# A change to a kernel

A Trainium2 kernel in raw Bass. Each change is traced through the code before it is run; then its result is given, and at the end why.

## The inputs

From the reference program:

~~~python
kernel_name = 'mk_conv_seq_d4_conv_nhwc768_r2_fec910'
~~~

The reference program's inputs, by name, type and shape:

~~~text
x: float32 [2, 64, 64, 384]
L0_conv_w1: float32 [2, 8, 48, 48]
L0_conv_b1: float32 [2, 8, 48]
L0_conv_w2: float32 [2, 8, 48, 48]
L0_conv_b2: float32 [2, 8, 48]
L1_conv_w1: float32 [2, 8, 48, 48]
L1_conv_b1: float32 [2, 8, 48]
L1_conv_w2: float32 [2, 8, 48, 48]
L1_conv_b2: float32 [2, 8, 48]
L2_conv_w1: float32 [8, 48, 48, 2]
L2_conv_b1: float32 [8, 48, 2]
L2_conv_w2: float32 [8, 48, 48, 2]
L2_conv_b2: float32 [8, 48, 2]
L3_conv_w1: float32 [2, 8, 48, 48]
L3_conv_b1: float32 [2, 8, 48]
L3_conv_w2: float32 [2, 8, 48, 48]
L3_conv_b2: float32 [2, 8, 48]
~~~

## The kernel

This version passes the check below. Parts that the changes do not touch are left out, as marked.

~~~python
import numpy as np
B, H, W, C = 2, 64, 64, 384
NB = 8
BS = C // NB
P = 128
NT = C // P
HP = H // 2
KW = W // 2 + 1
Q = 64
TOK = H * W
BANK = 512
BANKS = 8
ONE = BS
HALF = 64
MROWS = HALF + BS
LAMBDA = 0.01
S1_GROUP = 3
S1_UNITS = -(-HP // S1_GROUP)
T_GROUP = BANK // P
T1_UNITS = -(-KW // T_GROUP)
M_GROUP = BANK // H
M_GROUPS = -(-KW // M_GROUP)
STEPS = NB // 2 * M_GROUPS
TB = BS // NT
INV_UNITS = Q * H // BANK
PAIRS = -(-KW // 2)
PREP_OPERANDS, PREP_STEPS = 10, 15
TAIL = 5 * INV_UNITS
def group(n, size, total):
    return n * size, min(size, total - n * size)
def forward_order():
    s1 = [[("S1", t, g) for g in range(S1_UNITS)] for t in range(NT)]
    t1 = [[("T1", t, g) for g in range(T1_UNITS)] for t in range(NT)]
    return s1[0] + s1[1] + t1[0] + s1[2] + t1[1] + t1[2]
def inverse_order():
    s5, t2, s6 = ([[(s, t, u) for u in range(INV_UNITS)] for t in range(NT)] for s in ("S5", "T2", "S6"))
    return s5[0] + s5[1] + t2[0] + s5[2] + t2[1] + s6[0] + t2[2] + s6[1] + s6[2]
def s2_units(n):
    return -(-group(n % M_GROUPS, M_GROUP, KW)[1] // T_GROUP)
def conv_order():
    mid = []
    for n in range(STEPS + 2):
        if n < STEPS:
            mid += [("S2", n, u) for u in range(s2_units(n))]
        for lag, s in ((1, "S3"), (2, "S4")):
            if 0 <= n - lag < STEPS:
                mid += [(s, n - lag, 0), (s, n - lag, 1)]
    return forward_order() + mid + inverse_order()
def hartley_order():
    def cols(m):
        return range(group(m, 2, KW)[1])
    mid = [("F2", 0, k) for k in cols(0)] + [("CF", 0)]
    for m in range(PAIRS):
        mid += [("TJ", m, 0), ("TJ", m, 1)]
        if m + 1 < PAIRS:
            mid += [("F2", m + 1, k) for k in cols(m + 1)]
        mid += [("H1", m, 0), ("H1", m, 1)]
        if m + 1 < PAIRS:
            mid += [("CF", m + 1)]
        mid += [("H2", m)]
        if m > 0:
            mid += [("CI", m - 1, k) for k in cols(m - 1)]
    mid += [("CI", PAIRS - 1, k) for k in cols(PAIRS - 1)]
    return forward_order() + mid + inverse_order()
class Counts:
    VECTOR = {"S4", "S6", "CF", "H2", "CI"}
    SCALAR = {"S2", "S3", "F2", "TJ", "H1"}
    def __init__(self, order):
        self.order = order
        self.unit, self.by, self.emptied = {}, {}, {}
        self.vec = self.act = 0
        for n, key in enumerate(order):
            self.unit[key] = n
            self.by[key] = ("vec" if key[0] in self.VECTOR else "act" if key[0] in self.SCALAR
                            else ("vec", "act")[key[2] % 2])
            if self.by[key] == "vec":
                self.vec += 1
                self.emptied[key] = self.vec
            else:
                self.act += 1
                self.emptied[key] = self.act
        self.fills = len(order)
def slots():
    return np.array([NT * m + t for t in range(NT) for m in range(TB)])
def constants():
    def cos(a, n):
        return np.cos(2 * np.pi * (a % n) / n).round(17) + 0.0
    def sin(a, n):
        a = a % n
        s = np.sin(2 * np.pi * a / n)
        return np.where((2 * a) % n == 0, 0.0, s)
# ... lines 92 to 117 left out
            inv_w[j, 2 * k, j] = 2 * cw[k]
            inv_w[j, 2 * k + 1, j] = -2 * sw[k]
            inv_w_dht[j, 2 * k, j] = cw[k] - sw[k]
            inv_w_dht[j, 2 * k + 1, j] = cw[k] + sw[k]
    tile_c = (NT * np.arange(P)[None, :] + np.arange(NT)[:, None]).ravel()
    block_c = (BS * np.arange(NB)[:, None] + slots()[None, :]).ravel()
    cc = np.outer(tile_c, block_c)
    ccos, csin = cos(cc, C), sin(cc, C)
    fwd_c = np.stack([ccos.reshape(NT, P, C), csin.reshape(NT, P, C)], 1)
    fwd_c = fwd_c.transpose(2, 0, 1, 3)
    inv_c = np.zeros((2, HALF, NB // 2, 2, C))
    for b in range(NB):
        inv_c[b % 2, :BS, b // 2, 0] = ccos.T[b * BS:(b + 1) * BS]
        inv_c[b % 2, :BS, b // 2, 1] = -csin.T[b * BS:(b + 1) * BS]
    parts = {"identity": np.eye(P), "dft_w": dft_w, "dft_h": dft_h, "dft_h_uv": dft_h_uv, "inv_h": inv_h,
             "inv_h_dht": inv_h_dht, "inv_w": inv_w, "inv_w_dht": inv_w_dht}
    parts = {n: a.reshape(P, -1).astype(np.float32) for n, a in parts.items()}
    return parts, fwd_c.reshape(P, -1).astype(np.float32), inv_c.reshape(P, -1).astype(np.float32)
def build(nc, x, consts, fwd_c_dram, inv_c_dram, conv_w3, conv_w4, conv_bias, l1_w3, l1_w3_bias, l1_q, l1_e, l1_t,
          out, const_at):
# ... lines 138 to 141 left out
    ALU = mybir.AluOpType
    ACT = mybir.ActivationFunctionType
    conv, dht = Counts(conv_order()), Counts(hartley_order())
    ctx = ExitStack()
    with ctx:
        def sb(name, shape):
            return ctx.enter_context(nc.sbuf_tensor(name, shape, F32))
        def sem(name):
            return ctx.enter_context(nc.semaphore(name))
        def dram(name, shape):
            return nc.dram_tensor(name, shape, F32, kind="Internal").ap()
        after_l0 = dram("after_l0", (B, TOK, C))
        l1_sum = dram("l1_sum", (TOK, C))
        second_in = dram("second_in", (TOK, C))
        l1_first = dram("l1_first", (MROWS, NB * MROWS))
        l1_second = dram("l1_second", (MROWS, NB * HALF))
        X = sb("X", [P, NT, HP, P])
        mid = sb("mid", [P, NB * HALF * KW + 1528])
        D = sb("D", [P, KW, C])
        ring = sb("ring", [P, 2 * P * KW])
        const = sb("const", [P, consts.shape[1]])
        Bpad = mid[:, 0:NB * HALF * KW].rearrange("p (k b s) -> p k b s", b=NB, s=HALF)
        Bpair = mid[:, 0:NB * HALF * KW].rearrange("p (k a n) -> p k a n", a=NB // 2, n=P)
        Bm = mid[:, 0:KW * C].rearrange("p (k c) -> p k c", c=C)
        tables = mid[:, KW * C:KW * C + (2 * NT + NB) * C]
        warm = sb("warm", [P, 2])
        def cst(name):
            at, n = const_at[name]
            return const[:, at:at + n]
        identity, dft_w, dft_h, dft_h_uv = (cst(n) for n in ("identity", "dft_w", "dft_h", "dft_h_uv"))
        def A(t):
            return ring[:, (t % 2) * P * KW:(t % 2 + 1) * P * KW].rearrange("p (r k) -> p r k", k=KW)
        def E(t):
            at = (t % 2) * P * HP
            return ring[:, at:at + P * HP].rearrange("p (r h) -> p r h", h=HP)
        def G(t):
            return mid[:, (t % 2) * HP * P:(t % 2 + 1) * HP * P]
        def in_ring(sizes):
            at, views = 0, []
            for n in sizes:
                views.append(ring[:, at:at + n])
                at += n
            assert at <= 2 * P * KW
            return views
        W3, W4 = NB * MROWS, NB * 2 * BS
        modes0, modes1, hidden0, hidden1, clip0, clip1, w3, w4, bias = in_ring([2 * BANK] * 4 + [M_GROUP * BS] * 2 + [W3, W4, NB])
        modes, hidden, clip = (modes0, modes1), (hidden0, hidden1), (clip0, clip1)
        w3 = w3.rearrange("p (b r) -> p b r", r=MROWS)
        w4 = w4.rearrange("p (b r) -> p b r", r=2 * BS)
        UV, J0, J1, pair0, pair1, hid0, hid1, shrunk0, shrunk1, clip_l1, w3_l1, w4_l1, flipped0, flipped1 = in_ring(
            [2 * NT * P, NB * MROWS, NB * MROWS] + [BANK] * 7 + [NB * MROWS, NB * HALF, C, C])
        UV = UV.rearrange("p (a n) -> p a n", n=P)
        J = [v.rearrange("p (b r) -> p b r", r=MROWS) for v in (J0, J1)]
        pair, hid, shrunk, flipped = (pair0, pair1), (hid0, hid1), (shrunk0, shrunk1), (flipped0, flipped1)
        w3_l1 = w3_l1.rearrange("p (b r) -> p b r", r=MROWS)
        w4_l1 = w4_l1.rearrange("p (b r) -> p b r", r=HALF)
        fwd_c = tables[:, 0:2 * NT * C].rearrange("p (a c) -> p a c", c=C)
        inv_c = tables[:, 2 * NT * C:].rearrange("p (g a c) -> p g a c", a=2, c=C)
        Dflat = D[:, :, :].rearrange("p k c -> p (k c)")
        prep, at = {}, 0
        for name, n in (("v0", NB * MROWS), ("v1", NB * MROWS), ("v", NB * MROWS), ("q0", NB * MROWS), ("q1", NB * MROWS),
                        ("q", NB * MROWS), ("e0", NB * BS), ("e1", NB * BS), ("e", NB * BS), ("t0", NB * BS),
                        ("t1", NB * BS), ("w4", NB * HALF), ("d", NB * BS)):
            prep[name] = Dflat[:, at:at + n]
            at += n
        bank = [ctx.enter_context(nc.psum_tensor(f"bank{i}", [P, BANK], F32)) for i in range(BANKS)]
        filled = sem("filled")
        vec_emptied = sem("vec_emptied")
        act_emptied = sem("act_emptied")
# ... lines 211 to 218 left out
        tables_loaded = sem("tables_loaded")
# ... lines 220 to 225 left out
        stored = [sem(f"stored{t}") for t in range(NT)]
        second_stored = [sem(f"second_stored{t}") for t in range(NT)]
        pads_zeroed = sem("pads_zeroed")
        pads_written = sem("pads_written")
        flipped_loaded = [sem(f"flipped_loaded{n}") for n in range(2)]
        flipped_placed = sem("flipped_placed")
        def rows(a):
            return a.rearrange("(h p) c -> p h c", p=P)
        class Pass:
            def __init__(self, layer, plan, fills, vec, act):
                self.layer, self.plan = layer, plan
                self.fills, self.vec, self.act = fills, vec + 1, act + 1
                self.scale_in = 1.0 if layer in (0, 1) else 1.0 / H
                self.scale_out = {0: 1.0 / TOK, 1: 2.0 / (B * TOK * C)}.get(layer, 1.0 / H)
                self.inv_h = cst("inv_h_dht" if layer == 1 else "inv_h")
                self.inv_w = cst("inv_w_dht" if layer == 1 else "inv_w")
            def bank(self, key):
                return bank[self.plan.unit[key] % BANKS]
            def fill_of(self, key):
                return self.fills + self.plan.unit[key] + 1
            def wait_filled(self, eng, key):
                eng.wait_ge(filled, self.fill_of(key))
            def wait_emptied(self, eng, key):
                if self.plan.by[key] == "vec":
                    eng.wait_ge(vec_emptied, self.vec + self.plan.emptied[key])
                else:
                    eng.wait_ge(act_emptied, self.act + self.plan.emptied[key])
            def wait_bank(self, pe, key):
                n = self.plan.unit[key] - BANKS
                if n >= 0:
                    self.wait_emptied(pe, self.plan.order[n])
            def wait_both(self, eng, stage, t, last):
                self.wait_emptied(eng, (stage, t, last - 1))
                self.wait_emptied(eng, (stage, t, last))
        def pass_l0(i):
            return Pass(0, conv, i * conv.fills, i * conv.vec, i * conv.act)
        def pass_l1(i):
            return Pass(1, dht, i * dht.fills + 2 * conv.fills, i * dht.vec + 2 * conv.vec,
                        i * dht.act + 2 * conv.act)
        def pass_l23(i, layer):
            n = layer - 2
            return Pass(layer, conv, i * (2 * conv.fills) + (2 * conv.fills + 2 * dht.fills + n * conv.fills),
                        i * (2 * conv.vec) + (2 * conv.vec + 2 * dht.vec + n * conv.vec),
                        i * (2 * conv.act) + (2 * conv.act + 2 * dht.act + n * conv.act))
        def mlp_passes_before(i, layer):
            return i if layer == 0 else i * 2 + layer
        CLIPS = 2 * STEPS
        def clips_before(i, layer):
            if layer == 0:
                return i * CLIPS
            if layer == 1:
                return i * PAIRS + 2 * CLIPS
            return i * (2 * CLIPS) + (2 * PAIRS + layer * CLIPS)
        block = ctx.enter_context(nc.Block())
        @block.sync
        def _(sp):
            sp.dma_start(const[:, :], consts).then_inc(consts_loaded, 16)
            def load_x(src, t):
                sp.dma_start(X[:, t], rows(src)[:, :, t * P:(t + 1) * P]).then_inc(x_loaded[t], 16)
            def load_weights(p, n):
                p.wait_filled(sp, ("T1", NT - 1, T1_UNITS - 1))
                sp.dma_start(w3, conv_w3[n]).then_inc(weights_loaded, 16)
                sp.dma_start(w4[0:MROWS], conv_w4[n]).then_inc(weights_loaded, 16)
                sp.dma_start(bias[0:MROWS], conv_bias[n]).then_inc(weights_loaded, 16)
            def load_first(src, p, stores):
                sp.wait_ge(filled, p.fills - TAIL)
                for t in range(NT):
                    sp.wait_ge(stored[t], 16 * stores)
                    sp.dma_start(Dflat[:, t * HP * P:(t + 1) * HP * P].rearrange("p (h c) -> p h c", c=P),
                                 rows(src)[:, :, t * P:(t + 1) * P]).then_inc(first_loaded[t], 16)
            for i in range(B):
                for t in range(NT):
                    if i > 0:
                        sp.wait_ge(stored[t], 16 * i)
                    load_x(x[i], t)
                load_weights(pass_l0(i), 0)
            load_first(after_l0[0], pass_l1(0), 1)
            sp.wait_ge(filled, 2 * conv.fills)
            sp.dma_start(tables[:, 0:2 * NT * C], fwd_c_dram).then_inc(tables_loaded, 16)
            sp.dma_start(tables[:, 2 * NT * C:], inv_c_dram).then_inc(tables_loaded, 16)
            for t in range(NT):
                sp.wait_ge(stored[t], 16 * B)
            sp.wait_ge(prep_stored, 48)
            for i in range(B):
                p = pass_l1(i)
                if i > 0:
                    for t in range(NT):
                        sp.wait_ge(stored[t], 16 * (B + 1))
                        sp.wait_ge(second_stored[t], 16)
                        load_x(second_in, t)
                p.wait_filled(sp, ("T1", NT - 1, T1_UNITS - 1))
                sp.dma_start(w3_l1[0:MROWS].rearrange("p b r -> p (b r)"), l1_first).then_inc(l1_weights_loaded, 16)
                sp.dma_start(w4_l1[0:MROWS].rearrange("p b r -> p (b r)"), l1_second).then_inc(l1_weights_loaded, 16)
                image = after_l0[i].rearrange("(h w) c -> h w c", w=W)
                for m in range(PAIRS):
                    if m >= 2:
                        sp.wait_ge(flipped_placed, i * PAIRS + m - 1)
                    k0, nk = group(m, 2, KW)
                    for k in range(nk):
# ... lines 325 to 327 left out
            for i in range(B):
                if i > 0:
                    for t in range(NT):
                        sp.wait_ge(stored[t], 16 * (B + 2))
                        sp.wait_ge(second_stored[t], 32)
                        load_x(second_in, t)
                load_weights(pass_l23(i, 2), 1)
                load_weights(pass_l23(i, 3), 2)
        @block.gpsimd
        def _(pool):
# ... lines 338 to 347 left out
            pool.dma_start(l1_first[ONE:ONE + 1], l1_w3_bias).then_inc(prep_stored, 16)
            def store(p, dst):
                for t in range(NT):
                    p.wait_emptied(pool, ("S6", t, INV_UNITS - 1))
                    pool.dma_start(rows(dst)[:, :, t * P:(t + 1) * P], X[:, t]).then_inc(stored[t], 16)
            def store_second(n):
                for t in range(NT):
                    pool.wait_ge(differed[t], n)
                    if n == 2:
                        pool.wait_ge(halved, t + 1)
                    pool.dma_start(rows(second_in)[:, :, t * P:(t + 1) * P],
                                   Dflat[:, t * HP * P:(t + 1) * HP * P].rearrange("p (h c) -> p h c", c=P)
                                   ).then_inc(second_stored[t], 16)
            def zero_pads(p):
                if p.fills > 0:
                    pool.wait_ge(filled, p.fills)
                nc.gpsimd.memset(Bpad[:, :, :, BS:], 0.0).then_inc(pads_zeroed, 1)
# ... lines 365 to 391 left out
        def _(pe):
# ... lines 393 to 395 left out
                def s1(t):
                    x_ready(t)
                    for g in range(S1_UNITS):
                        key = ("S1", t, g)
                        p.wait_bank(pe, key)
                        h0, nh = group(g, S1_GROUP, HP)
                        for k in range(nh):
                            n = 4 * KW
                            mm = nc.tensor.matmul(p.bank(key)[:, k * n:(k + 1) * n], X[:, t, h0 + k], dft_w,
                                                  start=True, stop=True)
                        mm.then_inc(filled, 1)
                def t1(t):
                    p.wait_both(pe, "S1", t, S1_UNITS - 1)
                    for g in range(T1_UNITS):
                        key = ("T1", t, g)
                        p.wait_bank(pe, key)
                        k0, nk = group(g, T_GROUP, KW)
                        for k in range(nk):
                            mm = nc.tensor.transpose(p.bank(key)[:, k * P:(k + 1) * P], A(t)[:, :, k0 + k], identity)
                        mm.then_inc(filled, 1)
# ... lines 416 to 436 left out
                def t2(t):
                    p.wait_both(pe, "S5", t, INV_UNITS - 1)
                    for u in range(INV_UNITS):
                        key = ("T2", t, u)
                        p.wait_bank(pe, key)
                        for k in range(T_GROUP):
                            mm = nc.tensor.transpose(p.bank(key)[:, k * P:(k + 1) * P], E(t)[:, :, u * T_GROUP + k],
                                                     identity)
                        mm.then_inc(filled, 1)
                def s6(t):
                    p.wait_both(pe, "T2", t, INV_UNITS - 1)
                    for u in range(INV_UNITS):
                        key = ("S6", t, u)
                        p.wait_bank(pe, key)
                        nc.tensor.matmul(p.bank(key)[:, :], p.inv_w, G(t)[:, u * BANK:(u + 1) * BANK],
                                         start=True, stop=True).then_inc(filled, 1)
# ... lines 453 to 461 left out
            def mlp(p, i):
                def s2(n):
                    a, (k0, nk) = n // M_GROUPS, group(n % M_GROUPS, M_GROUP, KW)
                    for u in range(s2_units(n)):
                        key = ("S2", n, u)
                        p.wait_bank(pe, key)
                        at, cols = group(u, T_GROUP, nk)
                        for k in range(cols):
                            mm = nc.tensor.matmul(p.bank(key)[:, k * P:(k + 1) * P], Bpair[:, k0 + at + k, a], dft_h,
                                                  start=True, stop=True)
                        mm.then_inc(filled, 1)
                def s3(n):
                    a, (_, nk) = n // M_GROUPS, group(n % M_GROUPS, M_GROUP, KW)
                    p.wait_emptied(pe, ("S2", n, s2_units(n) - 1))
                    for b in range(2):
                        key = ("S3", n, b)
                        p.wait_bank(pe, key)
                        nc.tensor.matmul(p.bank(key)[0:MROWS, 0:nk * H], w3[:, 2 * a + b],
                                         modes[n % 2][:, b * BANK:b * BANK + nk * H],
                                         start=True, stop=True).then_inc(filled, 1)
                def s4(n):
                    a, (_, nk) = n // M_GROUPS, group(n % M_GROUPS, M_GROUP, KW)
                    for b in range(2):
                        key = ("S4", n, b)
                        p.wait_bank(pe, key)
                        p.wait_emptied(pe, ("S3", n, b))
                        for k in range(-(-nk // 2)):
                            tok = min(P, nk * H)
                            mm = nc.tensor.matmul(p.bank(key)[0:tok, k * 2 * BS:(k + 1) * 2 * BS],
                                                  hidden[n % 2][0:MROWS, b * BANK + k * P:b * BANK + k * P + tok],
                                                  w4[0:MROWS, 2 * a + b], start=True, stop=True)
                        mm.then_inc(filled, 1)
                passes = mlp_passes_before(i, p.layer)
                pe.wait_ge(pads_zeroed, passes + 1)
                for n in range(STEPS + 2):
# ... lines 497 to 502 left out
                    if 0 <= n - 2 < STEPS:
                        s4(n - 2)
                p.wait_emptied(pe, ("S4", STEPS - 1, 1))
            def hartley(p, i):
                def f2(m):
                    k0, nk = group(m, 2, KW)
                    for k in range(nk):
                        key = ("F2", m, k)
                        p.wait_bank(pe, key)
                        for t in range(NT):
                            mm = nc.tensor.matmul(p.bank(key)[:, t * P:(t + 1) * P], Bm[:, k0 + k, t * P:(t + 1) * P],
                                                  dft_h_uv, start=True, stop=True)
                        mm.then_inc(filled, 1)
                def cf(m):
                    key, nk = ("CF", m), group(m, 2, KW)[1]
                    p.wait_bank(pe, key)
                    p.wait_emptied(pe, ("F2", m, nk - 1))
                    for a in range(2 * NT):
                        mm = nc.tensor.matmul(p.bank(key)[0:nk * H, 0:C], UV[:, a, 0:nk * H], fwd_c[:, a],
                                              start=a == 0, stop=a == 2 * NT - 1)
                    mm.then_inc(filled, 1)
                def tj(m):
                    p.wait_emptied(pe, ("CF", m))
                    pe.wait_ge(flipped_placed, i * PAIRS + (m + 1))
                    for half in range(2):
                        key = ("TJ", m, half)
                        p.wait_bank(pe, key)
                        for b in range(4):
                            mm = nc.tensor.transpose(p.bank(key)[0:MROWS, b * P:(b + 1) * P], J[m % 2][:, half * 4 + b],
                                                     identity)
                        mm.then_inc(filled, 1)
                def h1(m):
                    nk = group(m, 2, KW)[1]
                    for half in range(2):
                        key = ("H1", m, half)
                        p.wait_bank(pe, key)
                        p.wait_emptied(pe, ("TJ", m, half))
                        for b in range(4):
                            mm = nc.tensor.matmul(p.bank(key)[0:MROWS, b * P:b * P + nk * H],
                                                  w3_l1[0:MROWS, half * 4 + b], pair[half][0:MROWS, b * P:b * P + nk * H],
                                                  start=True, stop=True)
                        mm.then_inc(filled, 1)
                def h2(m):
                    key, nk = ("H2", m), group(m, 2, KW)[1]
                    p.wait_bank(pe, key)
                    p.wait_emptied(pe, ("H1", m, 1))
                    for b in range(NB):
                        row, g = b % 2 * HALF, b // 2
                        mm = nc.tensor.matmul(p.bank(key)[row:row + HALF, g * P:g * P + nk * H], w4_l1[0:MROWS, b],
                                              hid[b // 4][0:MROWS, b % 4 * P:b % 4 * P + nk * H],
                                              start=True, stop=True)
                    mm.then_inc(filled, 1)
                def ci(m):
                    p.wait_emptied(pe, ("H2", m))
                    for k in range(group(m, 2, KW)[1]):
                        key = ("CI", m, k)
                        p.wait_bank(pe, key)
                        for g in range(NB // 2):
                            for half in range(2):
                                mm = nc.tensor.matmul(
                                    p.bank(key)[half * HALF:(half + 1) * HALF, 0:C],
                                    shrunk[m % 2][:, g * P + k * H:g * P + (k + 1) * H], inv_c[:, g, half],
                                    start=g == 0, stop=g == NB // 2 - 1)
                        mm.then_inc(filled, 1)
                f2(0)
                pe.wait_ge(tables_loaded, 32)
                cf(0)
                pe.wait_ge(pads_written, i * 2 + 2)
                pe.wait_ge(l1_weights_loaded, i * 32 + 32)
# ... lines 572 to 576 left out
                    if m + 1 < PAIRS:
                        cf(m + 1)
                    h2(m)
                    if m > 0:
                        ci(m - 1)
                ci(PAIRS - 1)
                p.wait_emptied(pe, ("CI", PAIRS - 1, group(PAIRS - 1, 2, KW)[1] - 1))
            pe.wait_ge(prep_step, PREP_OPERANDS)
            for b in range(NB):
                mm = nc.tensor.matmul(bank[BANKS - 1][0:MROWS, b * BS:(b + 1) * BS],
                                      prep["q"][0:BS, b * MROWS:(b + 1) * MROWS], prep["e"][0:BS, b * BS:(b + 1) * BS],
                                      start=True, stop=True)
            mm.then_inc(prep_product, 1)
            pe.wait_ge(consts_loaded, 16)
            pe.wait_ge(prep_step, PREP_STEPS)
# ... lines 592 to 596 left out
            def joined(t, n, loads):
                pe.wait_ge(mixed[t], n)
                pe.wait_ge(x_loaded[t], loads)
# ... lines 600 to 604 left out
            with pe.Fori(0, B) as i:
                for layer in (2, 3):
# ... lines 607 to 609 left out
                    inverse(p)
        def empty_forward(p, eng, me, copy, emptied):
            for key in p.plan.order:
                if key[0] not in ("S1", "T1") or p.plan.by[key] != me:
                    continue
                stage, t, g = key
                p.wait_filled(eng, key)
                if stage == "S1":
                    h0, nh = group(g, S1_GROUP, HP)
                    dst = A(t)[:, :, :].rearrange("p (a h) k -> p h a k", h=HP)[:, h0:h0 + nh]
                    src = p.bank(key)[:, 0:nh * 4 * KW].rearrange("p (h a k) -> p h a k", a=4, k=KW)
                else:
                    k0, nk = group(g, T_GROUP, KW)
                    if p.layer == 1:
                        dst = Bm[:, k0:k0 + nk, t * P:(t + 1) * P]
                        src = p.bank(key)[:, 0:nk * P].rearrange("p (k c) -> p k c", c=P)
                    else:
                        dst = Bpad[:, k0:k0 + nk, :, t * TB:(t + 1) * TB]
                        src = p.bank(key)[:, 0:nk * P].rearrange("p (k b c) -> p k b c", b=NB, c=TB)
                copy(dst, src).then_inc(emptied, 1)
        def empty_inverse(p, eng, me, copy, emptied):
            for key in p.plan.order:
                if key[0] not in ("S5", "T2", "S6") or p.plan.by[key] != me:
                    continue
                stage, t, u = key
                p.wait_filled(eng, key)
                if stage == "S5":
                    dst = E(t).rearrange("p (j q) h -> p q j h", j=2)[:, 8 * u:8 * u + 8]
                    copy(dst, p.bank(key)[:, :].rearrange("p (q j h) -> p q j h", j=2, h=HP)).then_inc(emptied, 1)
                elif stage == "T2":
                    copy(G(t)[:, u * BANK:(u + 1) * BANK], p.bank(key)[:, :]).then_inc(emptied, 1)
                else:
                    rows4 = X[:, t, 4 * u:4 * u + 4].rearrange("p h c -> p (h c)")
                    nc.vector.scalar_tensor_tensor(out=rows4, in0=p.bank(key)[:, :], scalar=p.scale_out, in1=rows4,
                                                   op0=ALU.mult, op1=ALU.add).then_inc(emptied, 1)
        @block.scalar
        def _(act):
            def copy(dst, src):
                return nc.scalar.activation(dst, src, ACT.Copy)
            def mlp(p, i):
                for n in range(STEPS + 1):
                    if n < STEPS:
                        nk = group(n % M_GROUPS, M_GROUP, KW)[1]
                        for u in range(s2_units(n)):
                            key = ("S2", n, u)
                            at, cols = group(u, T_GROUP, nk)
                            p.wait_filled(act, key)
                            for b in range(2):
                                src = p.bank(key)[b * HALF:(b + 1) * HALF, 0:cols * P].rearrange(
                                    "p (k a h) -> p k a h", a=2, h=H)
                                for ri in range(2):
                                    lo = b * BANK + at * H
                                    dst = modes[n % 2][ri * HALF:(ri + 1) * HALF, lo:lo + cols * H]
                                    moved = nc.scalar.activation(dst.rearrange("p (k h) -> p k h", h=H),
                                                                 src[:, :, ri], ACT.Copy, scale=p.scale_in)
                            moved.then_inc(act_emptied, 1)
                    if n == 0:
                        act.wait_ge(weights_loaded, mlp_passes_before(i, p.layer) * 48 + 48)
                    if n > 0:
                        nk, a = group((n - 1) % M_GROUPS, M_GROUP, KW)[1], (n - 1) // M_GROUPS
                        for b in range(2):
                            key, lo, blk = ("S3", n - 1, b), b * BANK, 2 * a + b
                            p.wait_filled(act, key)
                            nc.scalar.activation(hidden[(n - 1) % 2][0:MROWS, lo:lo + nk * H],
                                                 p.bank(key)[0:MROWS, 0:nk * H], ACT.Relu,
                                                 bias=bias[0:MROWS, blk:blk + 1]).then_inc(act_emptied, 1)
            def hartley(p):
                def f2(m):
                    for k in range(group(m, 2, KW)[1]):
                        key = ("F2", m, k)
                        p.wait_filled(act, key)
                        copy(UV[:, :, k * H:(k + 1) * H],
                             p.bank(key)[:, 0:C].rearrange("p (a n) -> p a n", n=H)).then_inc(act_emptied, 1)
                f2(0)
                for m in range(PAIRS):
                    n = group(m, 2, KW)[1] * H
                    for half in range(2):
                        key = ("TJ", m, half)
                        p.wait_filled(act, key)
                        copy(pair[half][0:MROWS].rearrange("p (b n) -> p b n", n=P)[:, :, 0:n],
                             p.bank(key)[0:MROWS].rearrange("p (b n) -> p b n", n=P)[:, :, 0:n]).then_inc(act_emptied, 1)
                    if m + 1 < PAIRS:
                        f2(m + 1)
                    for half in range(2):
                        key = ("H1", m, half)
                        p.wait_filled(act, key)
                        nc.scalar.activation(hid[half][0:MROWS].rearrange("p (b n) -> p b n", n=P)[:, :, 0:n],
                                             p.bank(key)[0:MROWS].rearrange("p (b n) -> p b n", n=P)[:, :, 0:n],
                                             ACT.Relu).then_inc(act_emptied, 1)
            act.wait_ge(vec_emptied, 1)
            nc.scalar.activation(warm[:, 1:2], warm[:, 0:1], ACT.Relu).then_inc(act_emptied, 1)
            with act.Fori(0, B) as i:
                p = pass_l0(i)
                empty_forward(p, act, "act", copy, act_emptied)
                mlp(p, i)
                empty_inverse(p, act, "act", copy, act_emptied)
            with act.Fori(0, B) as i:
                p = pass_l1(i)
                empty_forward(p, act, "act", copy, act_emptied)
                hartley(p)
                empty_inverse(p, act, "act", copy, act_emptied)
            with act.Fori(0, B) as i:
                for layer in (2, 3):
                    p = pass_l23(i, layer)
                    empty_forward(p, act, "act", copy, act_emptied)
                    mlp(p, i)
                    empty_inverse(p, act, "act", copy, act_emptied)
        @block.vector
        def _(vec):
            def copy(dst, src):
                return nc.vector.tensor_copy(dst, src)
            def clip_to(p, key, held, src, clips, done):
                p.wait_filled(vec, key)
                if done is not None:
                    vec.wait_ge(vec_emptied, p.vec + done)
                nc.vector.tensor_scalar(held, src, -LAMBDA, LAMBDA, ALU.max, ALU.min).then_inc(clipped, 1)
                vec.wait_ge(clipped, clips)
            def set_signs(p, i):
                vec.wait_ge(weights_loaded, mlp_passes_before(i, p.layer) * 48 + 48)
                for w, end in ((w3, P), (w4, MROWS)):
                    nc.vector.tensor_scalar(w[HALF:end, :, 0:BS], w[HALF:end, :, 0:BS], -1.0, None,
                                            ALU.mult).then_inc(weights_signed, 1)
            def mlp(p, i):
                set_signs(p, i)
                clips = clips_before(i, p.layer)
                Dtiles = D[:, :, :].rearrange("p k (t b c) -> p k t b c", t=NT, b=NB)
                for n in range(STEPS):
                    a, (k0, nk) = n // M_GROUPS, group(n % M_GROUPS, M_GROUP, KW)
                    pairs, parts = -(-nk // 2), min(2, nk)
                    for b in range(2):
# ... lines 740 to 745 left out
                        for part in range(parts):
                            half = slice(part * H, (part + 1) * H)
                            for ri in range(2):
                                dst = Dtiles[ri * H:(ri + 1) * H, k0 + part:k0 + nk:2, :, 2 * a + b]
                                moved = nc.vector.tensor_tensor(dst, src[half, :, ri], held[half, :, ri], ALU.subtract)
                        moved.then_inc(vec_emptied, 1)
            def hartley(p, i):
                clips = clips_before(i, 1)
                p.wait_filled(vec, ("T1", NT - 1, T1_UNITS - 1))
                both = ring[:, 2 * NT * P:2 * NT * P + 2 * NB * MROWS].rearrange("p (b r) -> p b r", r=MROWS)
                nc.vector.memset(both[:, :, ONE:ONE + 1], 1.0).then_inc(pads_written, 1)
                nc.vector.memset(both[:, :, ONE + 1:HALF], 0.0).then_inc(pads_written, 1)
                def cf(m):
                    key, n = ("CF", m), group(m, 2, KW)[1] * H
                    p.wait_filled(vec, key)
                    copy(J[m % 2][0:n, :, 0:BS],
                         p.bank(key)[0:n, 0:C].rearrange("p (b c) -> p b c", c=BS)).then_inc(vec_emptied, 1)
                def ci(m):
                    k0, nk = group(m, 2, KW)
                    for k in range(nk):
                        key = ("CI", m, k)
                        p.wait_filled(vec, key)
                        copy(D[:, k0 + k], p.bank(key)[:, 0:C]).then_inc(vec_emptied, 1)
                cf(0)
                for m in range(PAIRS):
                    if m + 1 < PAIRS:
                        cf(m + 1)
                    key, n = ("H2", m), group(m, 2, KW)[1] * H
                    src, held, dst = (v.rearrange("p (g n) -> p g n", n=P)[:, :, 0:n]
                                      for v in (p.bank(key)[:, :], clip_l1, shrunk[m % 2]))
                    clip_to(p, key, held, src, clips + (m + 1), p.plan.emptied[("H2", m - 1)] if m else None)
                    nc.vector.tensor_tensor(dst, src, held, ALU.subtract).then_inc(vec_emptied, 1)
                    if m > 0:
                        ci(m - 1)
                ci(PAIRS - 1)
            def mix(n, last, factor):
                for t in range(NT):
                    tile = X[:, t].rearrange("p h c -> p (h c)")
                    other = Dflat[:, t * HP * P:(t + 1) * HP * P]
                    last.wait_emptied(vec, ("S6", t, INV_UNITS - 1))
                    vec.wait_ge(first_loaded[t], 16 * n)
                    nc.vector.tensor_tensor(other, other, tile, ALU.subtract).then_inc(differed[t], 1)
                    vec.wait_ge(differed[t], n)
                    if n == 1:
                        vec.wait_ge(stored[t], 16 * B)
                    else:
                        nc.vector.tensor_scalar(other, other, 0.5, None, ALU.mult).then_inc(halved, 1)
                        vec.wait_ge(halved, t + 1)
                    nc.vector.scalar_tensor_tensor(out=tile, in0=tile, scalar=factor, in1=other,
                                                   op0=ALU.mult, op1=ALU.add).then_inc(mixed[t], 1)
            nc.vector.memset(warm[:, 0:1], 0.0).then_inc(vec_emptied, 1)
            steps = 0
            def step(ins):
                nonlocal steps
                steps += 1
                ins.then_inc(prep_step, 1)
            def after_steps():
                vec.wait_ge(prep_step, steps)
            def blocks(name, r):
                return prep[name].rearrange("p (b r) -> p b r", r=r)
# ... lines 806 to 894 left out
def kernel(x, **weights):
# ... lines 896 to 904 left out
    parts, fwd_c, inv_c = constants()
# ... lines 906 to 925 left out
    ins = [nc.dram_tensor(n, a.shape, mybir.dt.float32, kind="ExternalInput").ap() for n, a in arrays.items()]
    out = nc.dram_tensor("out", (B, TOK, C), mybir.dt.float32, kind="ExternalOutput").ap()
# ... lines 928 to 931 left out
~~~

## The check

Each version is built for the chip and then run in the instruction-level simulator with its race detector on. The run must end, and the outputs must be finite and agree with the reference within bounds. A version can fail by a data race, a semaphore race, a deadlock, NaN or inf, wrong values, a read of memory that it has not written, or a refusal by the build. The simulator fills memory that was never written with NaN and refuses most reads of bytes that still belong to an earlier tile.

## Change 1, to the kernel above

~~~diff
--- before.py
+++ after.py
@@ -24,6 +24,8 @@
 TB = BS // NT
 INV_UNITS = Q * H // BANK
 PAIRS = -(-KW // 2)
+EVEN = C // 2 + 1
+MIDDLE = P // 2 + 1
 PREP_OPERANDS, PREP_STEPS = 10, 15
 TAIL = 5 * INV_UNITS
 def group(n, size, total):
@@ -59,19 +61,20 @@
             mid += [("CF", m + 1)]
         mid += [("H2", m)]
         if m > 0:
-            mid += [("CI", m - 1, k) for k in cols(m - 1)]
-    mid += [("CI", PAIRS - 1, k) for k in cols(PAIRS - 1)]
+            mid += [("CI", m - 1, "even"), ("CI", m - 1, "odd")]
+    mid += [("CI", PAIRS - 1, "even"), ("CI", PAIRS - 1, "odd")]
     return forward_order() + mid + inverse_order()
 class Counts:
-    VECTOR = {"S4", "S6", "CF", "H2", "CI"}
-    SCALAR = {"S2", "S3", "F2", "TJ", "H1"}
+    VECTOR = {"S4", "S6", "CF", "H2", ("CI", "odd")}
+    SCALAR = {"S2", "S3", "F2", "TJ", "H1", ("CI", "even")}
     def __init__(self, order):
         self.order = order
         self.unit, self.by, self.emptied = {}, {}, {}
         self.vec = self.act = 0
         for n, key in enumerate(order):
             self.unit[key] = n
-            self.by[key] = ("vec" if key[0] in self.VECTOR else "act" if key[0] in self.SCALAR
+            kinds = {key[0], (key[0], key[-1])}
+            self.by[key] = ("vec" if kinds & self.VECTOR else "act" if kinds & self.SCALAR
                             else ("vec", "act")[key[2] % 2])
             if self.by[key] == "vec":
                 self.vec += 1
@@ -121,14 +124,15 @@
             inv_w_dht[j, 2 * k + 1, j] = cw[k] + sw[k]
     tile_c = (NT * np.arange(P)[None, :] + np.arange(NT)[:, None]).ravel()
     block_c = (BS * np.arange(NB)[:, None] + slots()[None, :]).ravel()
+    odd = np.zeros(C, bool)
+    odd[P // 2 + 1:P], odd[2 * P:] = True, True
     cc = np.outer(tile_c, block_c)
-    ccos, csin = cos(cc, C), sin(cc, C)
-    fwd_c = np.stack([ccos.reshape(NT, P, C), csin.reshape(NT, P, C)], 1)
-    fwd_c = fwd_c.transpose(2, 0, 1, 3)
-    inv_c = np.zeros((2, HALF, NB // 2, 2, C))
+    fwd_c = np.where(odd[:, None], sin(-cc, C), cos(cc, C)).reshape(NT, P, C).transpose(1, 0, 2)
+    inv = np.where(odd[:, None], -sin(cc, C), cos(cc, C)).T
+    inv = np.concatenate([inv[:, ~odd], inv[:, odd]], 1)
+    inv_c = np.zeros((2, HALF, NB // 2, C))
     for b in range(NB):
-        inv_c[b % 2, :BS, b // 2, 0] = ccos.T[b * BS:(b + 1) * BS]
-        inv_c[b % 2, :BS, b // 2, 1] = -csin.T[b * BS:(b + 1) * BS]
+        inv_c[b % 2, :BS, b // 2] = inv[b * BS:(b + 1) * BS]
     parts = {"identity": np.eye(P), "dft_w": dft_w, "dft_h": dft_h, "dft_h_uv": dft_h_uv, "inv_h": inv_h,
              "inv_h_dht": inv_h_dht, "inv_w": inv_w, "inv_w_dht": inv_w_dht}
     parts = {n: a.reshape(P, -1).astype(np.float32) for n, a in parts.items()}
@@ -156,14 +160,14 @@
         l1_first = dram("l1_first", (MROWS, NB * MROWS))
         l1_second = dram("l1_second", (MROWS, NB * HALF))
         X = sb("X", [P, NT, HP, P])
-        mid = sb("mid", [P, NB * HALF * KW + 1528])
+        mid = sb("mid", [P, NB * HALF * KW])
         D = sb("D", [P, KW, C])
         ring = sb("ring", [P, 2 * P * KW])
         const = sb("const", [P, consts.shape[1]])
         Bpad = mid[:, 0:NB * HALF * KW].rearrange("p (k b s) -> p k b s", b=NB, s=HALF)
         Bpair = mid[:, 0:NB * HALF * KW].rearrange("p (k a n) -> p k a n", a=NB // 2, n=P)
         Bm = mid[:, 0:KW * C].rearrange("p (k c) -> p k c", c=C)
-        tables = mid[:, KW * C:KW * C + (2 * NT + NB) * C]
+        tables = mid[:, KW * C:KW * C + (NT + NB // 2) * C]
         warm = sb("warm", [P, 2])
         def cst(name):
             at, n = const_at[name]
@@ -189,14 +193,14 @@
         w3 = w3.rearrange("p (b r) -> p b r", r=MROWS)
         w4 = w4.rearrange("p (b r) -> p b r", r=2 * BS)
         UV, J0, J1, pair0, pair1, hid0, hid1, shrunk0, shrunk1, clip_l1, w3_l1, w4_l1, flipped0, flipped1 = in_ring(
-            [2 * NT * P, NB * MROWS, NB * MROWS] + [BANK] * 7 + [NB * MROWS, NB * HALF, C, C])
-        UV = UV.rearrange("p (a n) -> p a n", n=P)
+            [NT * P, NB * MROWS, NB * MROWS] + [BANK] * 7 + [NB * MROWS, NB * HALF, C, C])
+        UV = UV.rearrange("p (t n) -> p t n", n=P)
         J = [v.rearrange("p (b r) -> p b r", r=MROWS) for v in (J0, J1)]
         pair, hid, shrunk, flipped = (pair0, pair1), (hid0, hid1), (shrunk0, shrunk1), (flipped0, flipped1)
         w3_l1 = w3_l1.rearrange("p (b r) -> p b r", r=MROWS)
         w4_l1 = w4_l1.rearrange("p (b r) -> p b r", r=HALF)
-        fwd_c = tables[:, 0:2 * NT * C].rearrange("p (a c) -> p a c", c=C)
-        inv_c = tables[:, 2 * NT * C:].rearrange("p (g a c) -> p g a c", a=2, c=C)
+        fwd_c = tables[:, 0:NT * C].rearrange("p (t c) -> p t c", c=C)
+        inv_c = tables[:, NT * C:].rearrange("p (g c) -> p g c", c=C)
         Dflat = D[:, :, :].rearrange("p k c -> p (k c)")
         prep, at = {}, 0
         for name, n in (("v0", NB * MROWS), ("v1", NB * MROWS), ("v", NB * MROWS), ("q0", NB * MROWS), ("q1", NB * MROWS),
@@ -229,6 +233,9 @@
         pads_written = sem("pads_written")
         flipped_loaded = [sem(f"flipped_loaded{n}") for n in range(2)]
         flipped_placed = sem("flipped_placed")
+        subtracted = sem("subtracted")
+        folded = sem("folded")
+        v_placed = sem("v_placed")
         def rows(a):
             return a.rearrange("(h p) c -> p h c", p=P)
         class Pass:
@@ -301,8 +308,8 @@
                 load_weights(pass_l0(i), 0)
             load_first(after_l0[0], pass_l1(0), 1)
             sp.wait_ge(filled, 2 * conv.fills)
-            sp.dma_start(tables[:, 0:2 * NT * C], fwd_c_dram).then_inc(tables_loaded, 16)
-            sp.dma_start(tables[:, 2 * NT * C:], inv_c_dram).then_inc(tables_loaded, 16)
+            sp.dma_start(tables[:, 0:NT * C], fwd_c_dram).then_inc(tables_loaded, 16)
+            sp.dma_start(tables[:, NT * C:], inv_c_dram).then_inc(tables_loaded, 16)
             for t in range(NT):
                 sp.wait_ge(stored[t], 16 * B)
             sp.wait_ge(prep_stored, 48)
@@ -506,6 +513,7 @@
             def hartley(p, i):
                 def f2(m):
                     k0, nk = group(m, 2, KW)
+                    pe.wait_ge(folded, i * PAIRS + (m + 1))
                     for k in range(nk):
                         key = ("F2", m, k)
                         p.wait_bank(pe, key)
@@ -517,9 +525,9 @@
                     key, nk = ("CF", m), group(m, 2, KW)[1]
                     p.wait_bank(pe, key)
                     p.wait_emptied(pe, ("F2", m, nk - 1))
-                    for a in range(2 * NT):
-                        mm = nc.tensor.matmul(p.bank(key)[0:nk * H, 0:C], UV[:, a, 0:nk * H], fwd_c[:, a],
-                                              start=a == 0, stop=a == 2 * NT - 1)
+                    for t in range(NT):
+                        mm = nc.tensor.matmul(p.bank(key)[0:nk * H, 0:C], UV[:, t, 0:nk * H], fwd_c[:, t],
+                                              start=t == 0, stop=t == NT - 1)
                     mm.then_inc(filled, 1)
                 def tj(m):
                     p.wait_emptied(pe, ("CF", m))
@@ -554,15 +562,14 @@
                     mm.then_inc(filled, 1)
                 def ci(m):
                     p.wait_emptied(pe, ("H2", m))
-                    for k in range(group(m, 2, KW)[1]):
-                        key = ("CI", m, k)
+                    n = group(m, 2, KW)[1] * H
+                    for part, cols in (("even", slice(0, EVEN)), ("odd", slice(EVEN, C))):
+                        key = ("CI", m, part)
                         p.wait_bank(pe, key)
                         for g in range(NB // 2):
-                            for half in range(2):
-                                mm = nc.tensor.matmul(
-                                    p.bank(key)[half * HALF:(half + 1) * HALF, 0:C],
-                                    shrunk[m % 2][:, g * P + k * H:g * P + (k + 1) * H], inv_c[:, g, half],
-                                    start=g == 0, stop=g == NB // 2 - 1)
+                            mm = nc.tensor.matmul(p.bank(key)[0:n, 0:cols.stop - cols.start],
+                                                  shrunk[m % 2][:, g * P:g * P + n], inv_c[:, g, cols],
+                                                  start=g == 0, stop=g == NB // 2 - 1)
                         mm.then_inc(filled, 1)
                 f2(0)
                 pe.wait_ge(tables_loaded, 32)
@@ -580,7 +587,8 @@
                     if m > 0:
                         ci(m - 1)
                 ci(PAIRS - 1)
-                p.wait_emptied(pe, ("CI", PAIRS - 1, group(PAIRS - 1, 2, KW)[1] - 1))
+                p.wait_emptied(pe, ("CI", PAIRS - 1, "even"))
+                p.wait_emptied(pe, ("CI", PAIRS - 1, "odd"))
             pe.wait_ge(prep_step, PREP_OPERANDS)
             for b in range(NB):
                 mm = nc.tensor.matmul(bank[BANKS - 1][0:MROWS, b * BS:(b + 1) * BS],
@@ -673,13 +681,30 @@
                             nc.scalar.activation(hidden[(n - 1) % 2][0:MROWS, lo:lo + nk * H],
                                                  p.bank(key)[0:MROWS, 0:nk * H], ACT.Relu,
                                                  bias=bias[0:MROWS, blk:blk + 1]).then_inc(act_emptied, 1)
-            def hartley(p):
+            def hartley(p, i):
                 def f2(m):
                     for k in range(group(m, 2, KW)[1]):
                         key = ("F2", m, k)
                         p.wait_filled(act, key)
-                        copy(UV[:, :, k * H:(k + 1) * H],
-                             p.bank(key)[:, 0:C].rearrange("p (a n) -> p a n", n=H)).then_inc(act_emptied, 1)
+                        cols = slice(k * H, (k + 1) * H)
+                        src = p.bank(key)[:, 0:NT * P].rearrange("p (t a n) -> p t a n", a=2, n=H)
+                        copy(UV[HALF:P, 0, cols], src[HALF:P, 0, 1]).then_inc(v_placed, 1)
+                        copy(UV[0:HALF, 0, cols], src[0:HALF, 0, 0])
+                        copy(UV[:, 1, cols], src[:, 1, 0])
+                        copy(UV[:, 2, cols], src[:, 2, 1])
+                        act.wait_ge(v_placed, i * KW + (2 * m + k + 1))
+                        copy(UV[HALF:MIDDLE, 0, cols], src[HALF:MIDDLE, 0, 0]).then_inc(act_emptied, 1)
+                def ci(m):
+                    key = ("CI", m, "even")
+                    p.wait_filled(act, key)
+                    k0, nk = group(m, 2, KW)
+                    for k in range(nk):
+                        src, dst = p.bank(key)[k * H:(k + 1) * H, 0:EVEN], D[0:H, k0 + k]
+                        copy(dst[:, 0:MIDDLE], src[:, 0:MIDDLE])
+                        copy(dst[:, P:2 * P], src[:, MIDDLE:])
+                        copy(dst[:, P - 1:P - MIDDLE + 1:-1], src[:, 1:MIDDLE - 1])
+                        last = copy(dst[:, C - 1:2 * P - 1:-1], src[:, MIDDLE:])
+                    last.then_inc(act_emptied, 1)
                 f2(0)
                 for m in range(PAIRS):
                     n = group(m, 2, KW)[1] * H
@@ -696,6 +721,9 @@
                         nc.scalar.activation(hid[half][0:MROWS].rearrange("p (b n) -> p b n", n=P)[:, :, 0:n],
                                              p.bank(key)[0:MROWS].rearrange("p (b n) -> p b n", n=P)[:, :, 0:n],
                                              ACT.Relu).then_inc(act_emptied, 1)
+                    if m > 0:
+                        ci(m - 1)
+                ci(PAIRS - 1)
             act.wait_ge(vec_emptied, 1)
             nc.scalar.activation(warm[:, 1:2], warm[:, 0:1], ACT.Relu).then_inc(act_emptied, 1)
             with act.Fori(0, B) as i:
@@ -706,7 +734,7 @@
             with act.Fori(0, B) as i:
                 p = pass_l1(i)
                 empty_forward(p, act, "act", copy, act_emptied)
-                hartley(p)
+                hartley(p, i)
                 empty_inverse(p, act, "act", copy, act_emptied)
             with act.Fori(0, B) as i:
                 for layer in (2, 3):
@@ -752,7 +780,7 @@
             def hartley(p, i):
                 clips = clips_before(i, 1)
                 p.wait_filled(vec, ("T1", NT - 1, T1_UNITS - 1))
-                both = ring[:, 2 * NT * P:2 * NT * P + 2 * NB * MROWS].rearrange("p (b r) -> p b r", r=MROWS)
+                both = ring[:, NT * P:NT * P + 2 * NB * MROWS].rearrange("p (b r) -> p b r", r=MROWS)
                 nc.vector.memset(both[:, :, ONE:ONE + 1], 1.0).then_inc(pads_written, 1)
                 nc.vector.memset(both[:, :, ONE + 1:HALF], 0.0).then_inc(pads_written, 1)
                 def cf(m):
@@ -761,15 +789,40 @@
                     copy(J[m % 2][0:n, :, 0:BS],
                          p.bank(key)[0:n, 0:C].rearrange("p (b c) -> p b c", c=BS)).then_inc(vec_emptied, 1)
                 def ci(m):
+                    key = ("CI", m, "odd")
+                    p.wait_filled(vec, key)
                     k0, nk = group(m, 2, KW)
                     for k in range(nk):
-                        key = ("CI", m, k)
-                        p.wait_filled(vec, key)
-                        copy(D[:, k0 + k], p.bank(key)[:, 0:C]).then_inc(vec_emptied, 1)
+                        src, dst = p.bank(key)[k * H:(k + 1) * H, 0:C - EVEN], D[H:P, k0 + k]
+                        copy(dst[:, MIDDLE:P], src[:, 0:P - MIDDLE])
+                        copy(dst[:, 2 * P:], src[:, P - MIDDLE:])
+                        nc.vector.tensor_scalar(dst[:, P - MIDDLE:0:-1], src[:, 0:P - MIDDLE], -1.0, None, ALU.mult)
+                        last = nc.vector.tensor_scalar(dst[:, 2 * P - 1:P - 1:-1], src[:, P - MIDDLE:], -1.0, None,
+                                                       ALU.mult)
+                    last.then_inc(vec_emptied, 1)
+                def fold(m):
+                    k0, nk = group(m, 2, KW)
+                    b = Bm[:, k0:k0 + nk]
+                    ranges = ((b[:, :, 1:P - MIDDLE + 1], b[:, :, P - 1:MIDDLE - 1:-1]),
+                              (b[:, :, P:2 * P], b[:, :, C - 1:2 * P - 1:-1]))
+                    for low, high in ranges:
+                        nc.vector.tensor_tensor(high, low, high, ALU.subtract).then_inc(subtracted, 1)
+                    vec.wait_ge(subtracted, i * (2 * PAIRS) + (2 * m + 2))
+                    for low, high in ranges:
+                        last = nc.vector.scalar_tensor_tensor(out=low, in0=low, scalar=2.0, in1=high,
+                                                              op0=ALU.mult, op1=ALU.subtract)
+                    last.then_inc(folded, 1)
+                p.wait_both(vec, "T1", NT - 1, T1_UNITS - 1)
+                fold(0)
+                fold(1)
+                for c in (0, MIDDLE - 1):
+                    nc.vector.memset(D[H:P, :, c:c + 1], 0.0)
                 cf(0)
                 for m in range(PAIRS):
                     if m + 1 < PAIRS:
                         cf(m + 1)
+                    if m + 2 < PAIRS:
+                        fold(m + 2)
                     key, n = ("H2", m), group(m, 2, KW)[1] * H
                     src, held, dst = (v.rearrange("p (g n) -> p g n", n=P)[:, :, 0:n]
                                       for v in (p.bank(key)[:, :], clip_l1, shrunk[m % 2]))
~~~

### Trace

1. Hunks in order.
   - `EVEN`=193, `MIDDLE`=65 are new.
   - `hartley_order` and `Counts` give CI two units per m, "even" (act) and "odd" (vec).
   - `constants` builds a 3-block `fwd_c` and a 4-group `inv_c`.
   - `mid` and `tables` shrink, `UV` becomes 3 blocks, so ring offsets move by 384.
   - `subtracted`, `folded`, `v_placed` are new semaphores; the table DMAs use new widths.
   - PE: f2 waits `folded`, cf runs 3 matmuls, ci runs 2 units, and the end waits on both.
   - act: f2 makes five copies per k, and a new ci writes `D[0:H]`.
   - vec: `both` moves; fold, memsets of D and a new ci are added.

2. Index algebra. Tile position t*128+p holds channel 3p+t. Its mirror is 384-c: t=0 maps p to 128-p, and position 128+p maps to 383-p. The odd mask covers 65..127 and 256..383, that is 63+128=191 = C-EVEN. Fold's ranges are 1:64 against 127..65 (63 each) and 128:256 against 383..256 (128 each). These pair correctly; 0 and 64 are self-mirrored.

3. Fold arithmetic. `high = low - high`, then `low = 2*low - high` gives low+high. The forward weight at an odd position is sin(-cc) there, equal to sin of the low channel, so (low-high)*sin(low) matches. For channels 0 and 192 the sine is zero, so dropping v loses nothing. The transform over H is linear in the columns, so folding first is valid.

4. Does UV take the right half? F2 yields columns (t, a, n). t=0 partitions 64..127 take a=1, 0..63 take a=0, and partition 64 is rewritten with a=0; t=1 takes a=0 and t=2 takes a=1. That equals the mask. The double write of partition 64 is separated by `act.wait_ge(v_placed, i * KW + (2 * m + k + 1))`: first trip 1, m=1 k=1 gives 4, last (m=16, k=0) 33 = KW, so i=1 starts at 34. The order is exact.

5. UV reuse: act's f2(m+1) waits for F2(m+1) filled, which PE issues after CF(m). Matmuls complete in program order per the Trainium skill's TensorE page, so CF(m) has read UV.

6. Fold semaphores. `subtracted` gains 2 per fold, 34 per image; the wait is 34i+2m+2: 2, 4, ..., 34. `folded` gains 1 per fold, 17 per image; PE waits 17i+m+1. Only the last of two scalar_tensor_tensor instructions increments; VectorE is a strict FIFO per the skill's PSUM page, and a signal on the last of several DVE instructions is also how mlp's `moved` closes.

7. Does fold read Bm before T1 is evacuated? `p.wait_both(vec, "T1", NT - 1, T1_UNITS - 1)` waits for units 7 (act) and 8 (vec) of t=2, the last T1 unit of each engine. Closed, including DVE's read of its own writes.

8. Deadlock? Vec runs fold 0, fold 1, cf(0), then cf(m+1), fold(m+2), H2(m), ci(m-1). PE's F2(m+1) needs fold(m+1), done one trip earlier (m=0: fold 1 before the loop). cf(m+1) needs F2(m+1), whose act copies precede H1(m). Act's ci(m-1) follows H1(m); PE reaches it after CF(m+1) and H2(m), neither of which needs act beyond H1(m). At m=16 fold and cf drop out and both ci(16) follow. No cycle. PE lines 572 to 576 are left out; the plan's order stands for them.

9. Counts. `kinds` contains ("CI","even") or ("CI","odd"), so `key[2] % 2` is never reached with a string. Plan order for act is TJ, F2, H1, CI even; act's code matches. Vec: CF, H2, CI odd matches. Fills for CI go from 33 to 34, consistently through `dht.fills`. Start-of-pass bank waits are left out, but S6's last 8 units fill all 8 banks at any alignment.

10. CI matmul: output `[0:n, 0:193 or 191]`, n=128 or 64, K=128; start at g=0, stop at g=3, within one bank. Even and odd sit in neighbouring banks, so act and vec do not meet in a bank. `inv_c` columns are non-odd then odd, matching slices 0:193 and 193:384.

11. D coverage. Act rows 0..63: 0..64, 128..255, mirrors 127..65 from src 1..63, and 383..256 from src 65..192. All 384 are written. Vec rows 64..127: 65..127, 256..383, negated mirrors 63..1 and 255..128, with 0 and 64 zeroed by memset. Complete; -sin is antisymmetric, so the signs hold. All 33 k are reached, and PE waits on both CI(16) parts before S5.

12. Legality. Copies from PSUM partitions 64..127 to SBUF 0..63 repeat the form of mlp's `modes` copies. Step -1 on the free axis fits the signed element step. Fold's in-place operands name identical elements, and both SBUF inputs start at partition 0. A one-partition operand at 64 is element-aligned.

13. Space. `mid` is 16896 words; tables end at 12672+7*384=15360. The host arrays are 3*384=1152 and 4*384=1536 columns, equal to the DMA slices. `both` starts at 384 = J0 and covers 1792, both J buffers. Layer 0's use of `mid` ends before `sp.wait_ge(filled, 2 * conv.fills)`.

14. Is the early `nc.vector.memset(D[H:P, :, c:c + 1], 0.0)` ordered with earlier users of D? PE's S5 reads precede the T1 fills that vec has waited on. The mix instructions are vec's own, and PE's wait on `mixed[t]` before S1 puts them ahead of the T1 fills that vec has waited on. The remaining reader is the pool DMA in `store_second`, whose source is `Dflat`, signalled by `second_stored`. The old version first wrote D only at ci(0), after PE had passed TJ. The wait protecting those writes is in left-out lines: if it stands on vec before hartley, the memset is covered; if it reaches vec only through `flipped_placed`, it is not. The printed vec hartley holds no such wait, so a wait by vec before the call is the plainer arrangement, but this is not shown.

15. Act is a new writer of D. It waits for CI filled, which follows H2 emptied by vec, so any wait vec made earlier carries over to act.

16. Weighing: the algebra, counts, coverage and orders close on printed lines. The riskiest new access is the D memset against the `second_stored` DMA, a possible data race resting on an unseen wait. The other new D writes close with `p.wait_emptied(pe, ("H2", m))`. The forecast is a pass, with a data race as the main alternative.

Verdict before the run: it passes the check (chance of passing: 77 in 100).

### Result

The version passed the check.

## Why change 1 passed

A near version failed with a data race:

~~~text
RaceCondition: Single-core race (core 0)
WRITE(ring) without proper synchronization with prior op WRITE(ring) which is DVE instruction #590, but this WRITE is only synchronized with DVE instructions through #585.
Prior Instruction I-11285 : DVE Memset wait:S[filled]>=R[DVE_tmp_11277] out=[dt.float32@ring_set+816:[[8448, 128], [112, 16]]] mode=Const constant=1065353216  update:S[pads_written]++1
Current Instruction I-265 :  PL TensorCopy wait:S[flipped_loaded0]>=32 out=[dt.float32@ring_set+448:[[8448, 128], [112, 8], [1, 48]]] in=[dt.float32@ring_set+7168:[[8448, 128], [16, 8], [128, 3], [1, 16]]]  update:S[flipped_placed]++1
~~~

From that version to this one:

~~~diff
--- before.py
+++ after.py
@@ -781,5 +781,5 @@
                 clips = clips_before(i, 1)
                 p.wait_filled(vec, ("T1", NT - 1, T1_UNITS - 1))
-                both = ring[:, 2 * NT * P:2 * NT * P + 2 * NB * MROWS].rearrange("p (b r) -> p b r", r=MROWS)
+                both = ring[:, NT * P:NT * P + 2 * NB * MROWS].rearrange("p (b r) -> p b r", r=MROWS)
                 nc.vector.memset(both[:, :, ONE:ONE + 1], 1.0).then_inc(pads_written, 1)
                 nc.vector.memset(both[:, :, ONE + 1:HALF], 0.0).then_inc(pads_written, 1)
~~~

The fragile place is the pad memset in vec's `hartley`. It addresses `ring` by a raw offset, while the change shrinks `UV` to `NT * P` = 384 words, so J0 now starts at word 384. `both = ring[:, NT * P:NT * P + 2 * NB * MROWS]` follows it: 16 blocks of 112 words, exactly J0 and J1. The memsets touch columns 48 and 49 to 63 of each block. The Pool copy writes columns 64 to 111, so the two need no order between them.

The near version kept `2 * NT * P` = 768. Its memset then begins at 768 + 48 = 816, which the message prints as `ring_set+816`. The Pool copy writes 48 words at 448 + 112b; for b = 3 that is 784 to 831, which contains 816. Pool is synchronised with DVE only through #585, and the memset is #590, hence the race on `ring`. In the old kernel 768 was itself J0's start, because `UV` held 6 blocks.

From the code, not run past the race: J's own ONE columns would stay unset, and `both` would end at 2560, past J1's end at 2176.

The rule comes from the message, the view offsets from the code, and the Pool copy's addresses from the message, as its line is left out: overlapping writes by two engines need a semaphore order.

On a chip. No chip run of this version is shown, and a pass in the simulator leaves that open.

The trace in hindsight. The forecast was right. The deciding step is 13: "`both` starts at 384 = J0 and covers 1792, both J buffers" recounts correctly (3*128; 16*112). It does not set the memset columns against Pool's writes into J, which the near run shows to be the risk.

Step 14 is false in "The remaining reader is the pool DMA in `store_second`": PE's prep matmuls also read D, through `prep["q"]` and `prep["e"]`, views of `Dflat`. Those are covered, since PE issues them before the layer-1 T1 fills that vec waits on.

Step 14's "plainer arrangement" is a guess about left-out lines; step 16 leans on it, and step 8 on the plan's order. The pass settles the D memset doubt for the simulator only.

To carry over. When a change resizes one view in a packed buffer, recompute every raw offset into that buffer that bypasses the view list, and compare the resulting words with what each other engine writes there.
